# A change to a kernel

A Trainium2 kernel in raw Bass. Each change is traced through the code before it is run; then its result is given, and at the end why.

## The inputs

From the reference program:

~~~python
kernel_name = 'mk_vit_tower_d1_tok_img256_r4_1b7fe9'
~~~

The reference program's inputs, by name, type and shape:

~~~text
x: float32 [16, 64, 128, 64]
L0_tok_W: float32 [64, 1152]
L0_attn_Wk: float32 [64, 64]
L0_attn_Wq: float32 [64, 64]
L0_attn_Wv: float32 [64, 64]
L0_attn_Wlr: float32 [64, 1]
L0_attn_blr: float32 [1]
L0_attn_Ws: float32 [2, 64, 64]
L0_attn_bs: float32 [2, 64]
L0_ffn_route_id: int32 [64]
L0_ffn_Wi: float32 [128, 64]
L0_ffn_bi: float32 [128]
L0_ffn_Wr: float32 [2, 16, 128, 128]
L0_ffn_br: float32 [2, 16, 128]
L0_ffn_Ws: float32 [2, 1, 128, 128]
L0_ffn_bs: float32 [2, 1, 128]
L0_ffn_Wo: float32 [64, 128]
L0_ffn_bo: float32 [64]
~~~

## The kernel

This version passes the check below. Parts that the changes do not touch are left out, as marked.

~~~python
from contextlib import ExitStack
import numpy as np
import concourse.bass as bass
from concourse import mybir
F32 = mybir.dt.float32
# ... lines 6 to 11 stand in the diff
NP = T // STRIDE
NJ = NP // 2
COLS = NJ * V
TILES = COLS // 128
HALF = STRIDE // 2
HID, EXPERTS, LAYERS = 128, 16, 2
GROUPS = 4
GV = V // GROUPS
GC = NP * GV
XW = 2 * D + 1
WE = HID + 1
LR, WD, MAX_ALR, ADAM_EPS, LN_EPS = 1e-3, 0.01, 0.1, 1e-8, 1e-5
PACK = [
# ... lines 25 to 33 stand in the diff
for _name, _w in PACK:
    AT[_name] = (_at, _at + _w)
    _at += _w
PACKED = _at
# ... lines 38 to 48 left out
        for parity, (part, f) in enumerate((EVEN[n], ODD[n])):
# ... lines 50 to 55 left out
FRONT = 4
def steps(eng, lag, unroll, step, front=FRONT, done=0):
    for i in range(done, front):
        step(i, i % unroll)
    with eng.Fori(0, (B - front) // unroll) as n:
        for k in range(unroll):
            step(n * unroll + front + k, (front + k) % unroll)
    for i in range(B, B + lag):
        step(i, i % unroll)
def real(c, n=B):
    return not isinstance(c, int) or 0 <= c < n
def since(c, first):
    return not isinstance(c, int) or c >= first
def tower(nc, x, tokw, pack, experts, route, out):
    ctx = ExitStack()
    with ctx:
        def sb(name, shape, dt=F32):
            return ctx.enter_context(nc.sbuf_tensor(name, shape, dt))
        def sem(name):
            return ctx.enter_context(nc.semaphore(name))
        hT = sb("hT", [128, B * COLS])
        xT = sb("xT", [128, B * COLS])
# ... lines 78 to 85 left out
        t_at = p_at + 2 * ROUNDS * HALF * D
        tails = xT[:, t_at:t_at + 2 * ROUNDS * D].rearrange("p (f o) -> p f o", o=D)
        patch_w = sb("patch_w", [128, HALF, 3, D])
        patch_end = sb("patch_end", [128, 2 * D])
        z_w = sb("z_w", [128, 2, 128])
# ... lines 91 to 101 stand in the diff
        params = sb("params", [128, 130])
# ... lines 103 to 109 stand in the diff
            a = arena[:, at[0]:at[0] + n]
            at[0] += n
            if len(shape) == 2:
                return a.rearrange("p (a b) -> p a b", b=shape[1])
            if len(shape) == 3:
                return a.rearrange("p (a b c) -> p a b c", b=shape[1], c=shape[2])
# ... lines 116 to 125 stand in the diff
        at[0] = 0
# ... lines 127 to 136 stand in the diff
        wr = rows[:, e0:e1].rearrange("p (l e n) -> p l e n", l=LAYERS, n=WE)
        e2 = e1 + LAYERS * 2 * GROUPS * WE
        assert e2 <= B * TILES * 2 * XW
        wuse = rows[:, e1:e2].rearrange("p (l s n) -> p l s n", l=LAYERS, n=WE)
        rows3 = rows[:, :].rearrange("p (t n) -> p t n", n=XW)
        bank = [ctx.enter_context(nc.psum_tensor(f"bank{n}", [128, COLS], F32)) for n in range(8)]
        def by(ap, n):
            return ap.rearrange("p (a n) -> p a n", n=n)
        x_in = [sem("x_in0"), sem("x_in1")]
# ... lines 146 to 155 stand in the diff
        m0_done, c0_done, m1_done, c1_done, ss_done, dd_done, dz1_done = (
            sem(n) for n in ("m0_done", "c0_done", "m1_done", "c1_done", "ss_done", "dd_done", "dz1_done"))
        back_done, dy_done, dz0_done, s0t_done, s0t_out, dz1t_done, dz1t_out, dz0t_done, dz0t_out = (
# ... lines 159 to 179 stand in the diff
            return tensor[:, bass.ds(c * n, n)]
        def h2_of(k):
            return h2[:, k // 2].rearrange("p j (b v) -> p b j v", b=2)[:, k % 2]
        block = ctx.enter_context(nc.Block())
        @block.sync
        def _(sp):
            def load_x(i, k):
                if since(i, 2):
                    sp.wait_ge(even_done, i - 1)
# ... lines 189 to 199 left out
            sp.wait_ge(gw_done, B)
            sp.dma_start(rows[:, e0:e1], experts).then_inc(wr_in, 16)
            def store(p, s, row):
                sp.wait_ge(out_added, 2 * p + 2)
                sp.dma_start(out_rows[bass.ds(row, 128), :], outs[:, s]).then_inc(out_dma[s], 16)
            with sp.Fori(0, B // 4) as n:
                for s in range(2):
                    store(2 * n + s, s, n * 256 + s * 128)
            for s in range(2):
                sp.wait_ge(out_dma[s], 16 * (B // 4))
        @block.tensor
# ... lines 211 to 221 stand in the diff
                    pe.wait_ge(x_in[k], 16 * (i - k) + 32)
                    if since(i, 2):
                        pe.wait_ge(added, i - 1)
                    xm = xb[:, k].rearrange("p (j o) (t v) -> p j o t v", o=2, t=HALF)
                    for t in (0, HALF - 1, *range(1, HALF - 1)):
                        lhs = patch_w[:, t, 0:2].rearrange("p a b -> p (a b)")
                        if t < HALF - 1:
                            last = mm(P_ODD[k][:, :], lhs, xm[:, :, 1, t], start=(t == 0), stop=(t == HALF - 2))
                        else:
                            mm(P_ODD[k][:, 0:COLS - V], lhs, xm[:, 0:NJ - 1, 1, t], start=False, stop=False,
                               skip_group_check=True)
                            mm(P_ODD[k][:, COLS - V:], patch_end[:, :], xm[:, NJ - 1, 1, t], start=False,
                               stop=False, skip_group_check=True)
# ... lines 235 to 243 stand in the diff
                    for t in range(HALF):
# ... lines 245 to 264 stand in the diff
            def learn(i, k):
                other = 1 - k
                if real(i):
                    pe.wait_ge(stored, i + 1)
                    if since(i, 1):
                        pe.wait_ge(t0_done, i)
                    mm(A_Z0[:, :], z_w[:, 0], cols(xT, i), start=True, stop=True).then_inc(z0_done, 1)
                if real(i - 1):
                    if since(i, 2):
                        pe.wait_ge(s0t_out, i - 1)
                    for t in range(TILES):
                        tile = slice(128 * t, 128 * t + 128)
                        last = tr(A_S0T[:, tile], s0[:, other, tile], w["ident"])
                    last.then_inc(s0t_done, 1)
                if real(i):
                    if since(i, 1):
                        pe.wait_ge(dd_done, i)
                    mm(A_D[:, :], d_w[:, :], cols(xT, i), start=True, stop=True).then_inc(d_done, 1)
                if real(i - 2):
# ... lines 284 to 286 left out
                    for t in range(TILES):
                        tile = slice(128 * t, 128 * t + 128)
                        last = tr(A_DZ0T[:, tile], dz0[:, k, tile], w["ident"])
                    last.then_inc(dz0t_done, 1)
                if real(i):
# ... lines 292 to 295 left out
                    mm(A_Z1[:, :], w["w1_bd"], s0[:, k], start=False, stop=True).then_inc(z1_done, 1)
                if real(i - 2):
# ... lines 298 to 300 left out
                    for t in range(2 * TILES):
                        first = isinstance(i, int) and i == 2 and t == 0
                        final = isinstance(i, int) and i == B + 1 and t == 2 * TILES - 1
                        last = mm(A_G[:, 0:XW], dzt[:, k, t], cols(rows, (i - 2) * 2 * TILES + t, XW),
                                  start=first, stop=final, skip_group_check=True)
                    last.then_inc(gw_done, 1)
                if real(i - 1):
# ... lines 308 to 310 left out
                    mm(A_BACK[:, :], w["w1t_bd"], c1[:, other], start=True, stop=True).then_inc(back_done, 1)
                    if since(i, 2):
                        pe.wait_ge(dz1t_out, i - 1)
                    for t in range(TILES):
                        tile = slice(128 * t, 128 * t + 128)
                        last = tr(A_DZ1T[:, tile], c1[:, other, tile], w["ident"])
                    last.then_inc(dz1t_done, 1)
            for i in range(2):
# ... lines 319 to 325 stand in the diff
            mm(A_Z1[:, 128:129], w["spread0"], grad_s[:, 128:129], start=True, stop=True)
            mm(A_Z1[:, 129:130], w["spread1"], grad_s[:, 128:129], start=True, stop=True)
            pe.wait_ge(learn_dve, 2)
            mm(A_Z1[:, 0:64], w["grad0"], gradt_s[:, 0:64], start=True, stop=True)
            mm(A_Z1[:, 64:128], w["grad1"], gradt_s[:, 64:128], start=True, stop=True).then_inc(learn_pe, 1)
            pe.wait_ge(learn_dve, 8)
            mm(A_D[:, 0:D], w["wqt_dd"][0:64], params[0:64, 0:D], start=True, stop=True).then_inc(learn_pe, 1)
            pe.wait_ge(learn_dve, 12)
            def retrieve(i, k):
                other = 1 - k % 2
                if real(i):
                    if since(i, 2):
                        pe.wait_ge(p0_done, i - 1)
                    mm(R_Z0[k % 2][:, :], r_w[:, :], cols(xT, i), start=True, stop=True).then_inc(rz0_done, 1)
                    if since(i, 2):
                        pe.wait_ge(y1_done, i - 1)
                    mm(R_Q[k % 2][:, :], w["wq_bd"], cols(xT, i), start=True, stop=True).then_inc(rq_done, 1)
                if real(i - 1):
                    pe.wait_ge(y1_done, i)
                    if since(i, 2):
                        pe.wait_ge(p1_done, i - 1)
                    mm(R_Z1[:, :], n1_bd[:, :], y1[:, other], start=True, stop=True).then_inc(rz1_done, 1)
                if k % 2 == 1 and since(i, 3):
                    pe.wait_ge(h2_done, i - 1)
                    if since(i, 5):
                        pe.wait_ge(h2t_out, i - 3)
                    pair = ((k - 3) % 4) // 2
                    for q in range(2):
                        for j in range(NJ // 2):
# ... lines 355 to 388 stand in the diff
                        pe.wait_ge(hF_ready, 2 * i - 4)
                    for b in range(2):
                        pe.wait_ge(h0_ready, 2 * i - 3 + b)
                        for g in range(2 * b, 2 * b + 2):
# ... lines 393 to 403 stand in the diff
                        for g in range(2 * b, 2 * b + 2):
# ... lines 405 to 411 stand in the diff
            act.wait_ge(setup_pe, 1)
# ... lines 413 to 443 stand in the diff
                other = 1 - k
                if real(i):
                    act.wait_ge(z0_done, i + 1)
# ... lines 447 to 452 left out
                    f(s0[:, k], A_Z0[:, :], ACT.Silu, bias=w["b0_dd"]).then_inc(s0_done, 1)
                    f(c0[:, k], A_Z0[:, :], ACT.Tanh, bias=half_b[:, 0:1], scale=0.5).then_inc(t0_done, 1)
# ... lines 455 to 458 left out
                if real(i):
                    act.wait_ge(z1_done, i + 1)
                    if since(i, 2):
                        act.wait_ge(c1_done, i - 1)
                        act.wait_ge(dz1t_done, i - 1)
                    f(s1[:, k], A_Z1[:, :], ACT.Silu, bias=w["b1_dd"]).then_inc(s1_done, 1)
# ... lines 465 to 471 stand in the diff
                other = 1 - k
                if real(i):
                    act.wait_ge(rz0_done, i + 1)
                    if since(i, 2):
                        act.wait_ge(y1_done, i - 1)
                    f(p0[:, k], R_Z0[k][:, :], ACT.Silu, bias=params[:, 128:129]).then_inc(p0_done, 1)
                if real(i - 1):
                    act.wait_ge(rz1_done, i)
                    if since(i, 3):
# ... lines 481 to 487 stand in the diff
                first, second = 2 * par, 2 * (1 - par)
                if real(i - 2):
                    if since(i, 3):
                        act.wait_ge(l1_done, 2 * i - 4)
                    for b in range(2):
# ... lines 493 to 503 stand in the diff
                    for b in range(2):
                        act.wait_ge(l1_done, 2 * i - 3 + b)
                        for g in range(2 * b, 2 * b + 2):
# ... lines 507 to 517 stand in the diff
                    for b in range(2):
                        act.wait_ge(l2_done, 2 * i - 3 + b)
                        for g in range(2 * b, 2 * b + 2):
                            src = E_H[first + b][:, (g % 2) * GC:(g % 2 + 1) * GC]
                            dst = hidF[:, ((k + 2) % 4) // 2].rearrange("p (j r) (b g v) -> p b g r j v", r=2, b=2, g=GROUPS)
                            last = f(dst[:, par, g], src.rearrange("p (r j v) -> p r j v", r=2, v=GV), ACT.Relu,
                                     bias=wuse[:, 1, par * GROUPS + g, HID:WE])
                        last.then_inc(hF_ready, 1)
            steps(act, 2, 4, route_experts, 2 * FRONT)
# ... lines 527 to 532 stand in the diff
               coef[:, :, 0:HALF].to_broadcast(wide), ALU.mult).then_inc(folded, 1)
            n = ROUNDS // 2
            while n:
                dve.wait_ge(folded, 1 + (ROUNDS // 2 // n).bit_length() - 1)
                tt(terms[:, 0:n], terms[:, 0:n], terms[:, n:2 * n], ALU.add).then_inc(folded, 1)
# ... lines 538 to 543 left out
            tt(patch_end[:, D:], even_sum[:, HALF - 1], odd_sum[:, HALF - 1], ALU.add).then_inc(folded, 1)
# ... lines 545 to 547 left out
            tt(patch_end[64:, D:], patch_end[64:, D:], tails[64:, 0], ALU.add).then_inc(folded, 1)
# ... lines 549 to 552 left out
            ts(route_f[:, 2], route_f[:, 0], float(EXPERTS), -1.0, ALU.subtract, ALU.mult).then_inc(route_step, 1)
            dve.wait_ge(route_step, 3)
            stt(route_f[:, 3], route_f[:, 0], float(EXPERTS), route_f[:, 1], ALU.is_lt, ALU.mult).then_inc(route_step, 1)
            dve.wait_ge(route_step, 4)
            tt(route_f[:, 1], route_f[:, 2], route_f[:, 3], ALU.mult).then_inc(route_step, 1)
            dve.wait_ge(route_step, 5)
            ts(route_ix[:], route_f[:, 1], -1.0, float(EXPERTS), ALU.mult, ALU.add).then_inc(route_step, 1)
# ... lines 560 to 580 stand in the diff
                    return tt(dzt[:, half[0], :, half[1] * D:(half[1] + 1) * D], by(src[:, :], D),
                              alr[:, bass.ds(c * 2 * TILES, 2 * TILES), :].to_broadcast([128, 2 * TILES, D]), ALU.mult)
                def twice_derivative(s, c, made, done):
                    stt(c[:, k], s[:, k], 1.0, c[:, k], ALU.subtract, ALU.mult).then_inc(made, 1)
                    dve.wait_ge(made, i + 1)
                    return stt(c[:, k], s[:, k], 1.0, c[:, k], ALU.add, ALU.subtract).then_inc(done, 1)
# ... lines 587 to 596 left out
                if real(i - 1):
                    dve.wait_ge(back_done, i)
                    dve.wait_ge(dz1_done, i)
                    stt(dd[:, other], A_BACK[:, :], 0.5, dd[:, other], ALU.mult, ALU.add).then_inc(dy_done, 1)
                if real(i):
                    dve.wait_ge(d_done, i + 1)
                    dve.wait_ge(ss_done, i + 1)
                    tt(dd[:, k], A_D[:, :], dd[:, k], ALU.add).then_inc(dd_done, 1)
# ... lines 605 to 630 left out
            nc.vector.reciprocal(adam[:, 2], adam[:, 1]).then_inc(learn_dve, 1)
            dve.wait_ge(learn_dve, 6)
            stt(adam[:, 0], adam[:, 0], LR, adam[:, 2], ALU.mult, ALU.mult).then_inc(learn_dve, 1)
            dve.wait_ge(learn_dve, 7)
            stt(params[:, :], old, 1.0 - LR * WD, adam[:, 0], ALU.mult, ALU.add).then_inc(learn_dve, 1)
            dve.wait_ge(learn_dve, 8)
            for h in range(2):
                part, at_h = slice(64 * h, 64 * h + 64), slice(64 * h, 64 * h + 64)
                nc.vector.tensor_copy(n1_bd[part, at_h], params[part, 64:128]).then_inc(learn_dve, 1)
            dve.wait_ge(learn_pe, 3)
            for h in range(2):
                part, at_h = slice(64 * h, 64 * h + 64), slice(64 * h, 64 * h + 64)
                nc.vector.tensor_copy(r_w[part, at_h], A_D[part, 0:D]).then_inc(learn_dve, 1)
            def retrieve(i, k):
                par = k % 2
                if real(i):
                    dve.wait_ge(rq_done, i + 1)
                    dve.wait_ge(p0_done, i + 1)
                    if since(i, 2):
                        dve.wait_ge(rz1_done, i - 1)
                        dve.wait_ge(h2_done, i - 1)
                    tt(y1[:, par], R_Q[par][:, :], p0[:, par], ALU.add).then_inc(y1_done, 1)
                if real(i - 1):
                    dve.wait_ge(hs_done, i)
# ... lines 655 to 694 stand in the diff
            while n:
# ... lines 696 to 702 stand in the diff
            nc.gpsimd.memset(odd_s[:, :, COLS - V:], 0.0)
            pool.wait_ge(w_in, 16)
            ts(half_b[:, 0:2], W[:, AT["b0_dd"][0]:AT["b1_dd"][1]], 0.5, 0.0, ALU.mult, ALU.add)
            ts(half_b[:, 2:3], w["blr"], 0.5, 0.0, ALU.mult, ALU.add)
            tt(d_w[:, :], w["wk_bd"], w["wv_bd"], ALU.subtract)
            for name in ("ws0", "ws1"):
                last = tt(w[name][:, 0:HID], w[name][:, 0:HID], w["ident"], ALU.add)
# ... lines 710 to 719 stand in the diff
                    pool.wait_ge(s1_done, i + 1)
                    if since(i, 2):
                        pool.wait_ge(dz0_done, i - 1)
                    tt(dd[:, k], s0[:, k], s1[:, k], ALU.add).then_inc(ss_done, 1)
                if real(i - 1):
# ... lines 725 to 728 left out
                    tt(dz0[:, other], dd[:, other], c0[:, other], ALU.mult).then_inc(dz0_done, 1)
            steps(pool, 1, 2, learn)
            def retrieve(i, k):
                par = k % 2
                if real(i - 1):
                    pool.wait_ge(p1_done, i)
# ... lines 735 to 745 stand in the diff
                if real(i):
                    if since(i, 2):
                        pool.wait_ge(l2_done, 2 * i - 2)
                        pool.wait_ge(hF_ready, 2 * i - 2)
                    for g in range(GROUPS):
                        e = pool.value_load(route_ix[0:1, bass.ds(i * GROUPS + g, 1)], min_val=0, max_val=EXPERTS)
                        for l, name in enumerate(("ws0", "ws1")):
# ... lines 753 to 758 stand in the diff
        return np.asarray(inputs[name])
    eye, zero = np.eye(64, dtype=np.float32), np.zeros((64, 64), np.float32)
    def bd(a):
        return np.block([[a, zero], [zero, a]])
    def down(a):
        return np.concatenate([a, a], 0)
# ... lines 765 to 784 stand in the diff
def kernel(**inputs):
    import concourse.bacc as bacc
    from concourse.bass_utils import run_bass_kernel_spmd
    tokw = np.asarray(inputs["L0_tok_W"]).reshape(D, 2, 9, C)
# ... lines 789 to 808 left out
~~~

## The check

Each version is built for the chip and then run in the instruction-level simulator with its race detector on. The run must end, and the outputs must be finite and agree with the reference within bounds. A version can fail by a data race, a semaphore race, a deadlock, NaN or inf, wrong values, a read of memory that it has not written, or a refusal by the build. The simulator fills memory that was never written with NaN and refuses most reads of bytes that still belong to an earlier tile.

## Change 1, to the kernel above

~~~diff
--- before.py
+++ after.py
@@ -6,6 +6,7 @@
 I32 = mybir.dt.int32
 ALU = mybir.AluOpType
 ACT = mybir.ActivationFunctionType
+AX = mybir.AxisListType
 B, C, T, V = 16, 64, 128, 64
 D = 64
 PATCH, STRIDE = 16, 8
@@ -25,9 +26,9 @@
     ("wk_bd", 128), ("wv_bd", 128), ("wq_bd", 128), ("w1_bd", 128), ("w1t_bd", 128),
     ("wkt_dd", 128), ("wqt_dd", 128), ("grad0", 128), ("grad1", 128),
     ("w0_dd", 64), ("w1_dd", 64), ("b0_dd", 1), ("b1_dd", 1),
-    ("wlr", 2), ("blr", 1), ("wit_dd", 128), ("bi", 1),
+    ("wlr_row", 64), ("blr", 1), ("wi0", 128), ("wi1", 128), ("bi", 1),
     ("ws0", WE), ("ws1", WE), ("wot", 64), ("bo", 64),
-    ("ident", 128), ("center", 128), ("mean", 128), ("spread0", 128), ("spread1", 128),
+    ("ident", 128), ("spread0", 128), ("spread1", 128),
 ]
 AT = {}
 _at = 0
@@ -91,11 +92,11 @@
         d_w = sb("d_w", [128, 128])
         r_w = sb("r_w", [128, 128])
         n1_bd = sb("n1_bd", [128, 128])
-        wi_p = sb("wi_p", [128, 2, 128])
         logit = sb("logit", [128, B * TILES * 2])
         alr = sb("alr", [128, B * TILES * 2, 1])
         half_b = sb("half_b", [128, 3])
         eps = sb("eps", [128, 1])
+        stats = sb("stats", [128, 4, 2, NP])
         grad_s = sb("grad_s", [128, XW])
         gradt_s = sb("gradt_s", [128, 128])
         adam = sb("adam", [128, 3, 130])
@@ -103,7 +104,7 @@
         route_sb = sb("route_sb", [1, B * GROUPS], I32)
         route_f = sb("route_f", [1, 4, B * GROUPS])
         route_ix = sb("route_ix", [1, B * GROUPS], I32)
-        arena = sb("arena", [128, 13 * 1024])
+        arena = sb("arena", [128, 14 * 1024])
         at = [0]
         def scratch(*shape):
             n = int(np.prod(shape))
@@ -116,10 +117,7 @@
             return a
         xb = scratch(2, 2 * NJ, HALF * V)
         odd_s = scratch(2, COLS)
-        sq = scratch(2, COLS)
-        std = scratch(2, COLS)
-        rstd = scratch(2, COLS)
-        xh = scratch(2, COLS)
+        h_new, cen, sq, xh, xlr = (scratch(2, COLS) for _ in range(5))
         at[0] = 0
         s0, c0, s1, c1, dd, dz0 = (scratch(2, COLS) for _ in range(6))
         dzt = scratch(2, 2 * TILES, 2 * D)
@@ -127,10 +125,11 @@
         p0, p1, hs, y1 = (scratch(2, COLS) for _ in range(4))
         h2 = scratch(2, NJ, 2 * V)
         at[0] = 0
-        sq2, std2, rstd2, x2 = (scratch(2, COLS) for _ in range(4))
+        x2 = scratch(2, NJ, 2 * V)
+        outs = scratch(2, NP * D)
         hid0, hid1 = (scratch(NP * V) for _ in range(2))
+        cen2, sq2, xh2 = (scratch(NP, D) for _ in range(3))
         hidF = scratch(2, NP, 2 * V)
-        outs = scratch(2, NP * D)
         resid = rows[:, 0:B // 2 * NP * D]
         e0 = B // 2 * NP * D
         e1 = e0 + LAYERS * (EXPERTS + 1) * WE
@@ -146,10 +145,13 @@
         w_in, tokw_in, wr_in, route_in = sem("w_in"), sem("tokw_in"), sem("wr_in"), sem("route_in")
         zeroed, folded, setup_pe, setup_act, setup_pool = (
             sem(n) for n in ("zeroed", "folded", "setup_pe", "setup_act", "setup_pool"))
-        odd_done, even_done, odd_out, added, centred, squared, var_done, rooted, rstd_done = (
-            sem(n) for n in ("odd_done", "even_done", "odd_out", "added", "centred", "squared",
-                             "var_done", "rooted", "rstd_done"))
-        normed, stored, turned, turned_out = (sem(n) for n in ("normed", "stored", "turned", "turned_out"))
+        odd_done, even_done, odd_out, added, turned, summed, centred, squared = (
+            sem(n) for n in ("odd_done", "even_done", "odd_out", "added", "turned", "summed",
+                             "centred", "squared"))
+        sq_summed, rooted, rate_done, normed, in_rows, xlr_done, logit_done, back_turned, stored = (
+            sem(n) for n in ("sq_summed", "rooted", "rate_done", "normed", "in_rows", "xlr_done",
+                             "logit_done", "back_turned", "stored"))
+        kept = sem("kept")
         alr_t, alr_done, tail_done = sem("alr_t"), sem("alr_done"), sem("tail_done")
         z0_done, d_done, z1_done, s0_done, t0_done, s1_done, t1_done = (
             sem(n) for n in ("z0_done", "d_done", "z1_done", "s0_done", "t0_done", "s1_done", "t1_done"))
@@ -159,21 +161,23 @@
             sem(n) for n in ("back_done", "dy_done", "dz0_done", "s0t_done", "s0t_out", "dz1t_done",
                              "dz1t_out", "dz0t_done", "dz0t_out"))
         gw_done, learn_pe, learn_dve = sem("gw_done"), sem("learn_pe"), sem("learn_dve")
-        rz0_done, rq_done, rz1_done, p0_done, p1_done, hs_done, y1_done, h2_done, h2_stored = (
+        rz0_done, rq_done, rz1_done, p0_done, p1_done, hs_done, y1_done, h2_done = (
             sem(n) for n in ("rz0_done", "rq_done", "rz1_done", "p0_done", "p1_done", "hs_done",
-                             "y1_done", "h2_done", "h2_stored"))
+                             "y1_done", "h2_done"))
         h2t_done, h2t_out = sem("h2t_done"), sem("h2t_out")
-        c2_done, sq2_done, v2_done, std2_done, rstd2_done, x2_done = (
-            sem(n) for n in ("c2_done", "sq2_done", "v2_done", "std2_done", "rstd2_done", "x2_done"))
+        summed2, centred2, squared2, sq_summed2, rooted2, rate2_done, normed2, turned2, biased = (
+            sem(n) for n in ("summed2", "centred2", "squared2", "sq_summed2", "rooted2", "rate2_done",
+                             "normed2", "turned2", "biased"))
+        x2_done = sem("x2_done")
         in_done, l1_done, l2_done, h0_ready, h1_ready, hF_ready = (
             sem(n) for n in ("in_done", "l1_done", "l2_done", "h0_ready", "h1_ready", "hF_ready"))
         wo_done, out_added, wuse_ready, route_step = (
             sem(n) for n in ("wo_done", "out_added", "wuse_ready", "route_step"))
         out_dma = [sem("out_dma0"), sem("out_dma1")]
-        P_ODD, P_EVEN, P_C, P_V, P_T, P_L = bank[0:2], bank[2], bank[3:5], bank[5], bank[6], bank[7]
+        P_ODD, P_EVEN, P_H, P_X, P_W = bank[0:2], bank[2], bank[3], bank[5], bank[7]
         A_Z0, A_Z1, A_D, A_BACK, A_S0T, A_DZ1T, A_DZ0T, A_G = bank
         R_Z0, R_Q, R_Z1, R_T = bank[0:2], bank[2:4], bank[4], bank[5:7]
-        E_H, E_C, E_V, E_O = bank[0:4], bank[4], bank[5], bank[6:8]
+        E_O, E_X, E_H = bank[0:2], bank[2:4], bank[4:8]
         xs = x.rearrange("b c (m h t) v -> b h c m (t v)", h=2, t=HALF)
         out_rows = out.rearrange("b (v n) d -> (b v) (n d)", n=NP)
         def cols(tensor, c, n=COLS):
@@ -211,11 +215,9 @@
         def _(pe):
             mm, tr = nc.tensor.matmul, nc.tensor.transpose
             pe.wait_ge(w_in, 16)
-            mm(P_L[:, 0:64], w["wkt_dd"][0:64], w["w0_dd"][0:64], start=True, stop=True)
-            mm(P_L[:, 64:128], w["wkt_dd"][0:64], w["w1_dd"][0:64], start=True, stop=True)
-            mm(P_L[:, 128:256], w["center"], w["wit_dd"], start=True, stop=True).then_inc(setup_pe, 1)
+            mm(P_W[:, 0:64], w["wkt_dd"][0:64], w["w0_dd"][0:64], start=True, stop=True)
+            mm(P_W[:, 64:128], w["wkt_dd"][0:64], w["w1_dd"][0:64], start=True, stop=True).then_inc(setup_pe, 1)
             pe.wait_ge(folded, SUMS + 2)
-            pe.wait_ge(setup_act, 1)
             def tokenize(i, k):
                 k = k % 2
                 if real(i):
@@ -235,9 +237,18 @@
                     last.then_inc(odd_done, 1)
                 if real(i - 1):
                     pe.wait_ge(added, i)
-                    if since(i, 3):
-                        pe.wait_ge(normed, i - 2)
-                    mm(P_C[1 - k][:, :], w["center"], cols(hT, i - 1), start=True, stop=True).then_inc(centred, 1)
+                    if since(i, 2):
+                        pe.wait_ge(centred, i - 1)
+                    for t in range(TILES):
+                        last = tr(P_H[:, 128 * t:128 * t + 128], h_new[:, 1 - k, 128 * t:128 * t + 128], w["ident"])
+                    last.then_inc(turned, 1)
+                if real(i - 2):
+                    pe.wait_ge(normed, i - 1)
+                    if since(i, 3):
+                        pe.wait_ge(stored, i - 2)
+                    for t in range(TILES):
+                        last = tr(P_X[:, 128 * t:128 * t + 128], xh[:, k, 128 * t:128 * t + 128], w["ident"])
+                    last.then_inc(back_turned, 1)
                 if real(i):
                     if since(i, 1):
                         pe.wait_ge(odd_out, i)
@@ -245,20 +256,6 @@
                         last = mm(P_EVEN[:, :], patch_w[:, t, 1:3].rearrange("p a b -> p (a b)"),
                                   xm[:, :, 0, t], start=(t == 0), stop=(t == HALF - 1))
                     last.then_inc(even_done, 1)
-                if real(i - 1):
-                    pe.wait_ge(squared, i)
-                    if since(i, 2):
-                        pe.wait_ge(rooted, i - 1)
-                    mm(P_V[:, :], w["mean"], sq[:, 1 - k], start=True, stop=True).then_inc(var_done, 1)
-                if real(i - 2):
-                    pe.wait_ge(normed, i - 1)
-                    if since(i, 3):
-                        pe.wait_ge(turned_out, i - 2)
-                    for t in range(TILES):
-                        tile = xh[:, k, 128 * t:128 * t + 128]
-                        tr(P_T[:, 128 * t:128 * t + 128], tile, w["ident"])
-                        last = mm(P_L[:, 2 * t:2 * t + 2], tile, w["wlr"], start=True, stop=True)
-                    last.then_inc(turned, 1)
             steps(pe, 1, 2, tokenize)
             pe.wait_ge(added, B)
             pe.wait_ge(setup_pool, 1)
@@ -319,7 +316,8 @@
                 learn(i, i)
                 if i == 0:
                     tokenize(B + 1, 1)
-                    pe.wait_ge(turned_out, B)
+                    pe.wait_ge(stored, B)
+                    pe.wait_ge(setup_act, 1)
             steps(pe, 2, 2, learn, done=2)
             pe.wait_ge(learn_dve, 1)
             tr(A_Z0[:, 0:128], grad_s[:, 0:128], w["ident"]).then_inc(learn_pe, 1)
@@ -355,34 +353,38 @@
                             last = tr(R_T[q][:, 128 * j:128 * j + 128], h2[:, pair, q * NJ // 2 + j], w["ident"])
                         last.then_inc(h2t_done, 1)
             steps(pe, 2, 4, retrieve)
-            pe.wait_ge(h2_stored, B)
             pe.wait_ge(h2t_out, B)
             def route_experts(i, k):
                 par = k % 2
                 first, second = 2 * par, 2 * (1 - par)
                 if real(i - 2):
-                    pe.wait_ge(x2_done, i - 1)
+                    pe.wait_ge(x2_done, i - 1 + par)
                     if since(i, 3):
                         pe.wait_ge(h1_ready, 2 * i - 4)
-                    xv = x2[:, par].rearrange("p (j g v) -> p g j v", g=GROUPS, v=GV)
+                    xv = x2[:, (k + 2) % 4 // 2].rearrange("p j (b g v) -> p b g j v", b=2, v=GV)[:, par]
                     for b in range(2):
                         hv = E_H[first + b][:, :].rearrange("p (g r j v) -> p r g j v", g=2, r=2, v=GV)
                         for r in range(2):
-                            last = mm(hv[:, r], wi_p[:, r], xv[:, 2 * b:2 * b + 2], start=True, stop=True)
+                            last = mm(hv[:, r], w[f"wi{r}"], xv[:, 2 * b:2 * b + 2], start=True, stop=True)
                         last.then_inc(in_done, 1)
-                if real(i):
-                    if since(i, 1):
-                        pe.wait_ge(sq2_done, i)
-                    mm(E_C[:, :], w["center"], cols(hT, i), start=True, stop=True).then_inc(c2_done, 1)
-                if par == 0 and since(i, 4):
-                    pe.wait_ge(hF_ready, 2 * i - 4)
+                if par == 1 and real(i):
+                    pe.wait_ge(normed2, (i + 1) // 2)
+                    if since(i, 3):
+                        pe.wait_ge(x2_done, i - 1)
+                    for j in range(NJ):
+                        tile = xh2[:, 2 * j:2 * j + 2].rearrange("p a b -> p (a b)")
+                        last = tr(E_X[j // 4][:, j % 4 * 128:(j % 4 + 1) * 128], tile, w["ident"])
+                        if j % 4 == 3:
+                            last.then_inc(turned2, 1)
+                if since(i, 4):
+                    if par == 0:
+                        pe.wait_ge(hF_ready, 2 * i - 4)
                     if since(i, 6):
-                        pe.wait_ge(out_added, i - 4)
-                    for n in range(NP):
-                        last = mm(E_O[n // NJ][:, n % NJ * D:(n % NJ + 1) * D], hidF[:, k // 2, n], w["wot"],
+                        pe.wait_ge(out_added, i - 5)
+                    for n in range(NJ):
+                        last = mm(E_O[par][:, n * D:(n + 1) * D], hidF[:, (k - par) // 2, NJ * par + n], w["wot"],
                                   start=True, stop=True)
-                        if n % NJ == NJ - 1:
-                            last.then_inc(wo_done, 1)
+                    last.then_inc(wo_done, 1)
                 if real(i - 2):
                     pe.wait_ge(wuse_ready, i - 1)
                     if since(i, 3):
@@ -393,11 +395,6 @@
                             last = mm(E_H[second + b][:, (g % 2) * GC:(g % 2 + 1) * GC], wuse[:, 0, par * GROUPS + g, 0:HID],
                                       hid0[:, g * GC:(g + 1) * GC], start=True, stop=True)
                         last.then_inc(l1_done, 1)
-                if real(i):
-                    pe.wait_ge(sq2_done, i + 1)
-                    if since(i, 1):
-                        pe.wait_ge(std2_done, i)
-                    mm(E_V[:, :], w["mean"], sq2[:, par], start=True, stop=True).then_inc(v2_done, 1)
                 if real(i - 2):
                     for b in range(2):
                         pe.wait_ge(h1_ready, 2 * i - 3 + b)
@@ -405,7 +402,7 @@
                             last = mm(E_H[first + b][:, (g % 2) * GC:(g % 2 + 1) * GC], wuse[:, 1, par * GROUPS + g, 0:HID],
                                       hid1[:, g * GC:(g + 1) * GC], start=True, stop=True)
                         last.then_inc(l2_done, 1)
-            steps(pe, 3, 4, route_experts, 2 * FRONT)
+            steps(pe, 4, 4, route_experts, 2 * FRONT)
         @block.scalar
         def _(act):
             f = nc.scalar.activation
@@ -413,31 +410,32 @@
             act.wait_ge(zeroed, 1)
             for h in range(2):
                 part = slice(64 * h, 64 * h + 64)
-                f(z_w[part, :, 64 * h:64 * h + 64], by(P_L[part, 0:128], 64), ACT.Copy)
-                last = f(wi_p[part, h], P_L[part, 128:256], ACT.Copy)
+                last = f(z_w[part, :, 64 * h:64 * h + 64], by(P_W[part, 0:128], 64), ACT.Copy)
             last.then_inc(setup_act, 1)
             def tokenize(i, k):
                 other = 1 - k
                 if real(i - 1):
                     act.wait_ge(centred, i)
                     if since(i, 3):
-                        act.wait_ge(var_done, i - 2)
-                    f(sq[:, other], P_C[other][:, :], ACT.Square).then_inc(squared, 1)
+                        act.wait_ge(sq_summed, i - 2)
+                    f(sq[:, other], cen[:, other], ACT.Square).then_inc(squared, 1)
+                if real(i - 2):
+                    act.wait_ge(back_turned, i - 1)
+                    f(cols(xT, i - 2), P_X[:, :], ACT.Copy).then_inc(stored, 1)
+                if real(i - 1):
+                    act.wait_ge(sq_summed, i)
+                    f(stats[:, 2, other, 0:NJ], stats[:, 1, other, 0:NJ], ACT.Sqrt, bias=eps[:, 0:1], scale=1 / D
+                      ).then_inc(rooted, 1)
+                if real(i - 2):
+                    act.wait_ge(normed, i - 1)
+                    f(rows3[:, bass.ds((i - 2) * 2 * TILES, 2 * TILES), 0:D], by(xh[:, k], D), ACT.Copy
+                      ).then_inc(in_rows, 1)
                 if real(i):
                     act.wait_ge(even_done, i + 1)
                     if since(i, 2):
                         act.wait_ge(added, i - 1)
                     f(odd_s[0:64, k], P_EVEN[0:64, :], ACT.Copy)
                     f(odd_s[64:128, k, 0:COLS - V], P_EVEN[64:128, V:], ACT.Copy).then_inc(odd_out, 1)
-                if real(i - 1):
-                    act.wait_ge(var_done, i)
-                    if since(i, 3):
-                        act.wait_ge(rstd_done, i - 2)
-                    f(std[:, other], P_V[:, :], ACT.Sqrt, bias=eps[:, 0:1]).then_inc(rooted, 1)
-                if real(i - 2):
-                    act.wait_ge(turned, i - 1)
-                    f(rows3[:, bass.ds((i - 2) * 2 * TILES, 2 * TILES), 0:D], by(P_T[:, :], D), ACT.Copy)
-                    f(cols(logit, i - 2, 2 * TILES), P_L[:, 0:2 * TILES], ACT.Copy).then_inc(turned_out, 1)
             act.wait_ge(setup_pool, 1)
             steps(act, 1, 2, tokenize)
             def learn(i, k):
@@ -465,7 +463,7 @@
                     f(c1[:, k], A_Z1[:, :], ACT.Tanh, bias=half_b[:, 1:2], scale=0.5).then_inc(t1_done, 1)
             learn(0, 0)
             tokenize(B + 1, 1)
-            act.wait_ge(turned_out, B)
+            act.wait_ge(logit_done, B)
             f(alr[:, :, 0], logit[:, :], ACT.Tanh, bias=half_b[:, 2:3], scale=0.5).then_inc(alr_t, 1)
             steps(act, 1, 2, learn, done=1)
             def retrieve(i, k):
@@ -481,7 +479,6 @@
                         act.wait_ge(hs_done, i - 2)
                     f(p1[:, other], R_Z1[:, :], ACT.Silu, bias=params[:, 129:130]).then_inc(p1_done, 1)
             steps(act, 1, 2, retrieve)
-            act.wait_ge(h2_stored, B)
             act.wait_ge(h2t_done, B)
             def route_experts(i, k):
                 par = k % 2
@@ -493,11 +490,11 @@
                         act.wait_ge(in_done, 2 * i - 3 + b)
                         f(hid0[:, b * COLS:(b + 1) * COLS], E_H[first + b][:, :], ACT.Relu, bias=w["bi"]
                           ).then_inc(h0_ready, 1)
-                if real(i):
-                    act.wait_ge(c2_done, i + 1)
-                    if since(i, 2):
-                        act.wait_ge(v2_done, i - 1)
-                    f(sq2[:, par], E_C[:, :], ACT.Square).then_inc(sq2_done, 1)
+                if par == 0 and real(i):
+                    act.wait_ge(centred2, i // 2 + 1)
+                    if since(i, 2):
+                        act.wait_ge(sq_summed2, i // 2)
+                    f(sq2, cen2, ACT.Square).then_inc(squared2, 1)
                 if real(i - 2):
                     if since(i, 3):
                         act.wait_ge(l2_done, 2 * i - 4)
@@ -507,11 +504,16 @@
                             last = f(hid1[:, g * GC:(g + 1) * GC], E_H[second + b][:, (g % 2) * GC:(g % 2 + 1) * GC],
                                      ACT.Relu, bias=wuse[:, 0, par * GROUPS + g, HID:WE])
                         last.then_inc(h1_ready, 1)
-                if real(i):
-                    act.wait_ge(v2_done, i + 1)
-                    if since(i, 2):
-                        act.wait_ge(rstd2_done, i - 1)
-                    f(std2[:, par], E_V[:, :], ACT.Sqrt, bias=eps[:, 0:1]).then_inc(std2_done, 1)
+                if par == 0 and real(i):
+                    act.wait_ge(sq_summed2, i // 2 + 1)
+                    f(stats[:, 2, 0], stats[:, 1, 0], ACT.Sqrt, bias=eps[:, 0:1], scale=1 / D).then_inc(rooted2, 1)
+                if par == 1 and real(i):
+                    for q in range(2):
+                        act.wait_ge(turned2, i + q)
+                        if since(i, 5):
+                            act.wait_ge(in_done, 2 * i - 6)
+                        f(x2[:, k // 2, q * NJ // 2:(q + 1) * NJ // 2].rearrange("p a b -> p (a b)"), E_X[q][:, :],
+                          ACT.Copy).then_inc(x2_done, 1)
                 if real(i - 2):
                     if since(i, 6):
                         act.wait_ge(wo_done, i - 4 - par)
@@ -527,6 +529,9 @@
         @block.vector
         def _(dve):
             tt, stt, ts = nc.vector.tensor_tensor, nc.vector.scalar_tensor_tensor, nc.vector.tensor_scalar
+            reduce = nc.vector.tensor_reduce
+            def each(a):
+                return a.rearrange("p (n o) -> p n o", o=1).to_broadcast([128, a.shape[1], D])
             dve.wait_ge(tokw_in, 16)
             wide = [128, 2 * ROUNDS, HALF, D]
             tt(terms.rearrange("p n s k o -> p (n s) k o"), freq_w.to_broadcast(wide),
@@ -560,21 +565,45 @@
             dve.wait_ge(setup_pool, 1)
             def tokenize(i, k):
                 other = 1 - k
+                if real(i - 1):
+                    total, sq_total, root, rate = (stats[:, n, other, 0:NJ] for n in range(4))
+                    tokens = by(P_H[:, :], D)
+                    dve.wait_ge(turned, i)
+                    if since(i, 3):
+                        dve.wait_ge(centred, i - 2)
+                    reduce(total, tokens, AX.X, ALU.add).then_inc(summed, 1)
+                    dve.wait_ge(summed, i)
+                    if since(i, 3):
+                        dve.wait_ge(squared, i - 2)
+                        dve.wait_ge(normed, i - 2)
+                    stt(by(cen[:, other], D), each(total), -1 / D, tokens, ALU.mult, ALU.add).then_inc(centred, 1)
+                if real(i - 2):
+                    dve.wait_ge(xlr_done, i - 1)
+                    reduce(cols(logit, i - 2, 2 * TILES), by(xlr[:, k], D), AX.X, ALU.add).then_inc(logit_done, 1)
+                if real(i - 1):
+                    dve.wait_ge(squared, i)
+                    if since(i, 3):
+                        dve.wait_ge(rooted, i - 2)
+                    reduce(sq_total, by(sq[:, other], D), AX.X, ALU.add).then_inc(sq_summed, 1)
+                    dve.wait_ge(rooted, i)
+                    if since(i, 3):
+                        dve.wait_ge(normed, i - 2)
+                    nc.vector.reciprocal(rate, root).then_inc(rate_done, 1)
+                    dve.wait_ge(rate_done, i)
+                    dve.wait_ge(centred, i)
+                    if since(i, 3):
+                        dve.wait_ge(back_turned, i - 2)
+                        dve.wait_ge(in_rows, i - 2)
+                        dve.wait_ge(xlr_done, i - 2)
+                    tt(by(xh[:, other], D), by(cen[:, other], D), each(rate), ALU.mult).then_inc(normed, 1)
                 if real(i):
                     dve.wait_ge(odd_done, i + 1)
                     dve.wait_ge(odd_out, i + 1)
-                    tt(cols(hT, i), P_ODD[k][:, :], odd_s[:, k], ALU.add).then_inc(added, 1)
-                if real(i - 1):
-                    dve.wait_ge(rooted, i)
-                    if since(i, 3):
-                        dve.wait_ge(normed, i - 2)
-                    nc.vector.reciprocal(rstd[:, other], std[:, other]).then_inc(rstd_done, 1)
-                    dve.wait_ge(rstd_done, i)
-                    if since(i, 3):
-                        dve.wait_ge(turned, i - 2)
-                        dve.wait_ge(stored, i - 2)
-                    tt(xh[:, other], P_C[other][:, :], rstd[:, other], ALU.mult).then_inc(normed, 1)
-            steps(dve, 1, 2, tokenize)
+                    if since(i, 2):
+                        dve.wait_ge(turned, i - 1)
+                        dve.wait_ge(kept, i - 1)
+                    tt(h_new[:, k], P_ODD[k][:, :], odd_s[:, k], ALU.add).then_inc(added, 1)
+            steps(dve, 2, 2, tokenize)
             def learn(i, k):
                 other = 1 - k
                 def turned_out_of(src, c, half):
@@ -655,40 +684,51 @@
                     dve.wait_ge(y1_done, i)
                     if since(i, 5):
                         dve.wait_ge(h2t_done, i - 4 + par)
-                        dve.wait_ge(h2_stored, i - 4)
                     tt(h2_of((k - 1) % 4), by(hs[:, 1 - par], V), by(y1[:, 1 - par], V), ALU.add).then_inc(h2_done, 1)
                 if par == 1 and since(i, 3):
                     for q in range(2):
                         dve.wait_ge(h2t_done, i - 2 + q)
-                        tt(by(cols(resid, i - 3 + q), D), by(R_T[q][:, :], D),
-                           w["bo"].rearrange("p (a n) -> p a n", a=1).to_broadcast([128, NJ, D]), ALU.add
-                           ).then_inc(h2t_out, 1)
+                        nc.vector.tensor_copy(cols(resid, i - 3 + q), R_T[q][:, :]).then_inc(h2t_out, 1)
             steps(dve, 2, 4, retrieve)
-            dve.wait_ge(h2_stored, B)
             dve.wait_ge(h2t_out, B)
             def route_experts(i, k):
                 par = k % 2
-                if real(i):
-                    dve.wait_ge(std2_done, i + 1)
-                    if since(i, 2):
-                        dve.wait_ge(x2_done, i - 1)
-                    nc.vector.reciprocal(rstd2[:, par], std2[:, par]).then_inc(rstd2_done, 1)
-                    dve.wait_ge(rstd2_done, i + 1)
-                    if since(i, 2):
-                        dve.wait_ge(in_done, 2 * i - 2)
-                    tt(x2[:, par], cols(hT, i), rstd2[:, par], ALU.mult).then_inc(x2_done, 1)
-                if par == 0 and since(i, 4):
-                    s = k // 2
-                    if since(i, 8):
+                if par == 0 and real(i):
+                    n = i // 2
+                    total, sq_total, root, rate = (stats[:, m, 0] for m in range(4))
+                    tokens = cols(resid, n, NP * D).rearrange("p (n d) -> p n d", d=D)
+                    if since(i, 2):
+                        dve.wait_ge(centred2, n)
+                    reduce(total, tokens, AX.X, ALU.add).then_inc(summed2, 1)
+                    dve.wait_ge(summed2, n + 1)
+                    if since(i, 2):
+                        dve.wait_ge(normed2, n)
+                    stt(cen2, each(total), -1 / D, tokens, ALU.mult, ALU.add).then_inc(centred2, 1)
+                if since(i, 4):
+                    s = (k - par) // 2
+                    if par == 0 and since(i, 8):
                         dve.wait_ge(out_dma[s], 4 * i - 16 - 8 * s)
-                    for q in range(2):
-                        dve.wait_ge(wo_done, i - 3 + q)
-                        tt(outs[:, s, q * COLS:(q + 1) * COLS], E_O[q][:, :], cols(resid, i - 4 + q), ALU.add
-                           ).then_inc(out_added, 1)
-            steps(dve, 3, 4, route_experts, 2 * FRONT)
+                    dve.wait_ge(wo_done, i - 3)
+                    if par == 0:
+                        dve.wait_ge(biased, (i - 2) // 2)
+                    tt(outs[:, s, par * COLS:(par + 1) * COLS], E_O[par][:, :], cols(resid, i - 4), ALU.add
+                       ).then_inc(out_added, 1)
+                if par == 0 and real(i):
+                    dve.wait_ge(squared2, n + 1)
+                    reduce(sq_total, sq2, AX.X, ALU.add).then_inc(sq_summed2, 1)
+                    dve.wait_ge(rooted2, n + 1)
+                    nc.vector.reciprocal(rate, root).then_inc(rate2_done, 1)
+                    dve.wait_ge(rate2_done, n + 1)
+                    dve.wait_ge(centred2, n + 1)
+                    if since(i, 2):
+                        dve.wait_ge(turned2, i)
+                    tt(xh2, cen2, each(rate), ALU.mult).then_inc(normed2, 1)
+            steps(dve, 4, 4, route_experts, 2 * FRONT)
         @block.gpsimd
         def _(pool):
             tt, ts = nc.gpsimd.tensor_tensor, nc.gpsimd.tensor_scalar
+            def across(row, n):
+                return row.rearrange("p (a d) -> p a d", a=1).to_broadcast([128, n, D])
             pool.wait_ge(tokw_in, 16)
             tt(tails, freq_w[:, :, 0], coef[:, :, HALF].to_broadcast([128, 2 * ROUNDS, D]), ALU.mult).then_inc(tail_done, 1)
             n = ROUNDS
@@ -696,7 +736,7 @@
                 pool.wait_ge(tail_done, 1 + (ROUNDS // n).bit_length() - 1)
                 tt(tails[:, 0:n], tails[:, 0:n], tails[:, n:2 * n], ALU.add).then_inc(tail_done, 1)
                 n //= 2
-            for buffer in (z_w, r_w, n1_bd, wi_p):
+            for buffer in (z_w, r_w, n1_bd):
                 last = nc.gpsimd.memset(buffer[:], 0.0)
             last.then_inc(zeroed, 1)
             nc.gpsimd.memset(eps[:], LN_EPS)
@@ -710,10 +750,16 @@
             last.then_inc(setup_pool, 1)
             nc.gpsimd.memset(rows3[:, :, 2 * D:], 1.0).then_inc(setup_pool, 1)
             def tokenize(i, k):
-                if real(i):
-                    pool.wait_ge(normed, i + 1)
-                    nc.gpsimd.tensor_copy(cols(xT, i), xh[:, k]).then_inc(stored, 1)
-            steps(pool, 0, 2, tokenize)
+                other = 1 - k
+                if real(i):
+                    pool.wait_ge(added, i + 1)
+                    nc.gpsimd.tensor_copy(cols(hT, i), h_new[:, k]).then_inc(kept, 1)
+                if real(i - 1):
+                    pool.wait_ge(normed, i)
+                    if since(i, 3):
+                        pool.wait_ge(logit_done, i - 2)
+                    tt(by(xlr[:, other], D), by(xh[:, other], D), across(w["wlr_row"], NJ), ALU.mult).then_inc(xlr_done, 1)
+            steps(pool, 1, 2, tokenize)
             def learn(i, k):
                 other = 1 - k
                 if real(i):
@@ -735,11 +781,7 @@
                     if since(i, 3):
                         pool.wait_ge(h2_done, i - 2)
                     tt(hs[:, 1 - par], cols(hT, i - 1), p1[:, 1 - par], ALU.add).then_inc(hs_done, 1)
-                if real(i - 2):
-                    pool.wait_ge(stored, B)
-                    pool.wait_ge(h2_done, i - 1)
-                    nc.gpsimd.tensor_copy(by(cols(hT, i - 2), V), h2_of((k - 2) % 4)).then_inc(h2_stored, 1)
-            steps(pool, 2, 4, retrieve)
+            steps(pool, 1, 2, retrieve)
             pool.wait_ge(wr_in, 16)
             pool.wait_ge(route_step, 6)
             def route_experts(i, k):
@@ -753,6 +795,10 @@
                             last = tt(wuse[:, l, k * GROUPS + g], wr[:, l, bass.ds(e, 1)].rearrange("p o n -> p (o n)"),
                                       w[name], ALU.add)
                     last.then_inc(wuse_ready, 1)
+                if k % 2 == 1:
+                    pool.wait_ge(centred2, (i + 1) // 2)
+                    pair = cols(resid, (i - 1) // 2, NP * D).rearrange("p (n d) -> p n d", d=D)
+                    tt(pair, pair, across(w["bo"], NP), ALU.add).then_inc(biased, 1)
             steps(pool, 0, 2, route_experts)
 def packed(inputs):
     def f(name):
@@ -765,20 +811,21 @@
     wk, wq, wv, w1 = f("L0_attn_Wk"), f("L0_attn_Wq"), f("L0_attn_Wv"), f("L0_attn_Ws")[1]
     wlr = f("L0_attn_Wlr")
     ws, bs = f("L0_ffn_Ws"), f("L0_ffn_bs")
-    third = np.full((64, 64), 1.0 / D, np.float32)
+    wi = f("L0_ffn_Wi")
     parts = {
         "wk_bd": bd(wk), "wv_bd": bd(wv), "wq_bd": bd(wq), "w1_bd": bd(w1), "w1t_bd": bd(w1.T),
         "wkt_dd": np.block([[wk.T, wk.T], [zero, zero]]), "wqt_dd": np.block([[wq.T, wq.T], [zero, zero]]),
         "grad0": np.block([[wk, wk], [zero, zero]]), "grad1": np.block([[wk, wk], [eye, eye]]),
         "w0_dd": down(f("L0_attn_Ws")[0]), "w1_dd": down(w1),
         "b0_dd": down(f("L0_attn_bs")[0][:, None]), "b1_dd": down(f("L0_attn_bs")[1][:, None]),
-        "wlr": np.block([[wlr, zero[:, :1]], [zero[:, :1], wlr]]),
+        "wlr_row": np.tile(wlr.T, (128, 1)),
         "blr": np.tile(f("L0_attn_blr")[None, :], (128, 1)),
-        "wit_dd": down(f("L0_ffn_Wi").T), "bi": f("L0_ffn_bi")[:, None],
+        "wi0": np.concatenate([wi.T, 0 * wi.T], 0), "wi1": np.concatenate([0 * wi.T, wi.T], 0),
+        "bi": f("L0_ffn_bi")[:, None],
         "ws0": np.concatenate([ws[0, 0].T, bs[0, 0][:, None]], 1),
         "ws1": np.concatenate([ws[1, 0].T, bs[1, 0][:, None]], 1),
         "wot": f("L0_ffn_Wo").T, "bo": np.tile(f("L0_ffn_bo")[None, :], (128, 1)),
-        "ident": np.eye(128, dtype=np.float32), "center": bd(eye - third), "mean": bd(third),
+        "ident": np.eye(128, dtype=np.float32),
         "spread0": np.block([[eye, eye], [zero, zero]]), "spread1": np.block([[zero, zero], [eye, eye]]),
     }
     return np.ascontiguousarray(np.concatenate([parts[n] for n, _ in PACK], 1))
~~~

### Trace

1. Hunks in order.
- AX alias. PACK swaps `wlr` and `wit_dd` for `wlr_row` (64), `wi0`, `wi1`, and drops `center`, `mean`.
- `wi_p` goes and `stats` [128,4,2,NP] arrives. The arena grows to 14*1024, with new scratch layouts for tokenize and route.
- Semaphores are renamed; banks become P_H=3, P_X=5, P_W=7, E_O=0:2, E_X=2:4, E_H=4:8.
- PE: transposes replace the centre and mean matmuls. ACT: Square from `cen`, copies to `xT` and `rows`, and Sqrt on `stats`.
- DVE: reductions, `cen`, `xh`, `h_new`. Pool: `kept`, `xlr`, `biased`.
- Route phase: layer norm on `resid` in token layout, one pair of batches per even step.

2. Shapes. T=128 and STRIDE=8 give NP=16, NJ=8, COLS=512, TILES=4, and B=16. In tokenize, `h_new`, `cen`, `sq`, `xh`, `xlr` take 1024 floats each, 5120 in total. `xb` is 2*16*256=8192 and `odd_s` 1024. The sum is 14336 = 14*1024, so it fits exactly. Route: `x2` 2*8*128=2048, `outs` 2048, `hid0` and `hid1` 2048, three of 1024 = 3072, `hidF` 2*16*128=4096. The sum is 13312, which fits. The arena gains 4 KiB per partition. PACK loses 2+128+128+128 and gains 64+256, a net -66 floats; `wi_p` frees 256 floats and `stats` adds 128. The net growth is 1024-66-256+128=830 floats, about 3.2 KiB. The total cannot be formed from the printed lines.

3. Setup. ACT writes `z_w` from P_W after `setup_pe`. P_W is bank 7, and tokenize no longer uses bank 7. A_G is also bank 7 and is first written in `learn` at i=2. PE waits `setup_act` after `tokenize(B + 1, 1)` at i=0, but `learn(0, 0)` comes first and reads `z_w[:, 0]`. What orders that read? ACT issues the `z_w` activations before all of tokenize, and `learn(0,0)` on PE waits `stored, 1`. Before that PE waited `added, B`, which depends on DVE and on `odd_out, 16` from ACT. ACT is a strict FIFO and those increments fire at completion of later ACT instructions, so the `z_w` copies have completed in engine order. Does the race detector accept a later instruction's completion on the same in-order engine? In the same file, `f(odd_s[0:64, k], ...)` carries no increment and only its successor does, and `last.then_inc(setup_act, 1)` covers two copies. The same form covers `z_w`. Next, `setup_pool`: PE waits it before `learn`.

4. PE tokenize, trip i=0. `xb[0]` goes to P_ODD[0], then P_EVEN with `even_done`=1. Trip i=1: odd, then `added, 1`, then transpose of `h_new[0]` into bank 3 with `turned`=1; the wait `centred, i-1` starts at i=2. P_H is single: DVE reads it in `reduce` and `stt`, and `centred` comes after both. At i=2 PE waits `centred, 1`. P_X at i=2: waits `normed, 1` and reads `xh[k=0]`, which is batch 0. At i=3 it waits `stored, 1`. Sound.

5. P_ODD[k] reuse at i=2 waits `added, 1`. P_EVEN at i=1 waits `odd_out, 1`. ACT `odd_out` at i waits `even_done, i+1` and `added, i-1` for reuse of `odd_s[k]`. DVE's `h_new[k]` at i waits `turned, i-1` and `kept, i-1`, covering batch i-2. Sound. Is `xb` still guarded? Line `pe.wait_ge(added, i - 1)` stays, and the sync side waits `even_done`.

6. Deadlock in tokenize at trip i. ACT order: Square(i-1), copy(i-2), Sqrt(i-1), rows(i-2), odd(i). DVE order: sum and centre(i-1), logit(i-2), sq_sum(i-1), recip, xh(i-1), added(i). PE order: odd(i), turn(i-1), back(i-2), even(i). DVE at i needs `turned, i`, which needs `added, i` from the previous DVE trip. `centred` → ACT Square; ACT copy(i-2) needs `back_turned, i-1`, where PE needs `normed, i-1` from DVE's previous trip. Then `sq_summed, i` needs DVE's `logit` step, where `xlr_done, i-1` needs `normed, i-1` and Pool order. Pool at trip i: `kept` waits `added, i+1`, then `xlr(i-1)`. DVE's wait for `xlr_done, i-1` is Pool's trip i-1, which needs `added, i`, already met. Then `added` at i needs `kept, i-1`, met by trip i-2. No cycle.

7. Lag. DVE runs `steps(dve, 2, 2, tokenize)`: i=17 does `logit` for batch 15. ACT runs `steps(act, 1, 2, tokenize)`, so trips to 16; then `learn(0, 0)` and `tokenize(B + 1, 1)`, the same as PE. ACT `learn(0,0)` waits `z0_done, 1`, and PE issues `learn(0,0)` before its tokenize(17); PE at `learn(0,0)` then waits for `s0_done` from ACT, which is issued. The z1 matmul needs s0 and ACT's s1 waits on it. PE `learn(0,0)` also does the D matmul into bank 2, where P_EVEN was last read through `odd_out, 16`, waited by `added, 16`. A_Z1 is bank 1: P_ODD, read until `added, 16`. A_Z0 is bank 0.

8. `learn(0,0)` overwrites arena space while tokenize batch 15 is still alive. `learn` layout: `s0` 0-1023, `c0` -2047, `s1` -3071, `c1` -4095, `dd` -5119, `dz0` -6143, `dzt` 2*8*128=2048 -8191. Tokenize: `xb` 0-8191, `odd_s` 8192-9215, then `h_new` onward above 9216. The `learn` buffers stop at 8192 (`xb`), so `xh`, `xlr` and `cen` are untouched. PE's final `xb` read precedes `even_done, 16`, which `odd_out` and `added` follow. ACT's `s0` write follows `z0_done`, after PE issue order. Pool's `dd` comes after `s1_done`. Sound.

9. Banks at that point: PE tokenize(17) writes P_X, bank 5, which is A_DZ1T; its first learn use is at i=1. PE waits `stored, B` after i=0. A_BACK is bank 3 = P_H: used at i=1, and last read by DVE `centred, 16`. `stored, 16` needs `normed, 16`, made after `centred`. A_S0T is bank 4, unused before. Sound.

10. `rows` and `alr`. ACT in-order `in_rows, 16` is issued at tokenize(17), before later ACT work. The gradient matmul reads `rows` at i=2, with waits in left-out lines on `dzt`, which needs `alr`, whose tanh is issued on ACT after rows(15). `alr` waits `logit_done, B`: DVE's trip 17 makes it, before DVE's `learn`. Sound. `rows[..., D:2D]` is written by the s0t copy in left-out lines.

11. `hT` is now written by Pool only (`kept`), and read by Pool's `hs` in retrieve. Pool reading what Pool wrote: Pool's own wait on `dz0_done` in `learn` lies between, and covers the `hT` writes before it. Does any other engine read `hT`? Route's uses were removed. Before tokenize, `xT` holds `tails` and terms; Pool's first `hT` write waits `added, 1`, which follows PE's wait on `folded, SUMS + 2`. The DVE fold reads of `tails` precede that. ACT's `xT` write follows `back_turned`. Sound.

12. Correctness of `xh`. `h_new` is (o,d) x (j,v). The transpose gives rows (j%2, v) and columns (tile, o, d). `by(..., D)` is 8 groups of 64 = NJ. Sum, centre, square, `Sqrt(scale*sum+eps)`, reciprocal, and multiply give the layer norm. `rows` XW=129 per (tile, half), 8 groups. The new `each(total)` takes `a.shape[1]`=8, legal. `stt` reads one PSUM operand (`tokens`) and `each(total)` as SBUF. `wlr.T` is 1x64, tiled to [128,64], and `across(w["wlr_row"], NJ)` matches.

13. `stats` lifetimes: total is written at i, its last reader being `centred`(i-2). `rate` waits `normed, i-2`. `root` is written by ACT at i-1 after `sq_summed, i`. Must the reciprocal of i-2 be finished? `sq_summed, i` is a DVE completion after `rate_done, i-2` was waited on DVE. Sound. `sq` by ACT waits `sq_summed, i-2`. `cen` waits `normed, i-2` and `squared, i-2`.

14. Retrieve. Arena: `p0`, `p1`, `hs`, `y1` 0-4095, `h2` 2*8*128 → shape scratch(2, NJ, 2V)=2048, to 6143. Resid is `h2` transposed, without `bo`; PE waits `h2t_out, B`. `resid` covers `rows[:, 0:8*1024]`; `cols(resid, i-3+q)` is 512 wide, with 16 of them.
- R_T[q] holds columns j in {q*4..}, each [ (b v), d-pair ] by (o d): token n=2j+o. Pair n of `cols(resid, n, 1024)` has 16 tokens of 64. Consistent.

15. Route, even i, DVE: pair n=i//2; i=0 → 0, i=2 → 1. When i is the symbolic `n * unroll + front + k`, is `i // 2` allowed? Trips in `steps(..., 4, 4, route_experts, 8)` have `front`=8 with symbolic i = 4n+8+k. `i // 2` on a loop expression: in retrieved passing code, is any `//` applied to a symbolic value? The printed lines show only `k // 2` and `n * 256`. Here `(i + 1) // 2` feeds wait values and `(i - 1) // 2` an address. The documentation of bass expressions says they are lowered to register operations; floor division by a power of two is not ruled out or confirmed. Pool uses the same with unroll 2.

16. Route centring versus `bo`. DVE trip 0: `summed2`=1, `centred2`=1. Pool's trip 1 waits `centred2, 1`, adds `bo` on pair 0, and `biased`=1. DVE trip i=4 waits `biased, (4-2)//2`=1, pair 0. i=6: `biased, 2`, pair 1. Correct. ACT's Square does not read `resid`. Pool's trip 1 before that does weights for i=1: `l2_done, 2i-2` waits start at i=2.

17. PE trip 1: `normed2, 1`, transposes into E_X (banks 2,3), `turned2`=2. ACT trip 1 waits `turned2, 1` and `2`, writes `x2[0]`, `x2_done`=2. PE trip 2 (batch 0, par=0): `x2_done, 1`. Batch 0's view `xv` uses all j, `[:, par]` over b, and `x2` half q=0 carries j 0-3 only. Does the matmul for par=0 need q=1? Its `xv[:, 2 * b:2 * b + 2]` is [p, g, j(8), v], j over all NJ=8. 8 of them, so yes. ACT's line `x2[:, k // 2, q * NJ // 2:(q + 1) * NJ // 2]` writes j 0-3 at q=0 (`x2_done`=1) and j 4-7 at q=1 (`x2_done`=2). PE trip 2 passes at 1 and has no other wait before its first matmul. The q=1 copy was cleared to start by `turned2, 2`, which PE itself gave in trip 1. Nothing orders that copy's write of j 4-7 before PE's read. It is an unordered write and read of the same SBUF bytes.

18. PE trip 3, par=1: `x2_done, i - 1 + par` is 3. ACT trip 1 leaves the count at 2. The third increment comes from ACT trip 3, which waits `turned2, 3`; PE makes that increment later in trip 3, behind the wait. A cycle follows: PE stops with `x2_done` at 2. It is certain, but one trip later than the read in step 17.

19. Remaining places. `wo_done`: i=4 gives 1, and DVE waits `i-3`=1. `out_added` at i=6 waits 2 for E_O[0], where 1 suffices, and DVE reaches 2 in trip 5. `outs` and store: 2 increments per pair, consistent with `2 * p + 2`. E_H first and second banks keep the old waits.

20. Weighing. Two faults come from one wait value. The unordered read at trip 2 lies on every schedule: after the first copy's increment PE is released while ACT's second 512-column copy still has to run. The hang at trip 3 is equally certain but later in simulated time. With the race detector on, the forecast is that the conflict on `x2` is reported first; a hang report is the alternative.

Verdict before the run: it fails with a data race (chance of passing: 3 in 100).

### Result

The version failed with a data race.

~~~text
RaceCondition: Single-core race (core 0)
WRITE(arena) without proper synchronization with prior op READ(arena) which is PE instruction #802, but this WRITE is only synchronized with PE instructions through #800.
Prior Instruction I-850 :  PE Matmult out=[dt.float32@bank4_set+128:[[512, 128], [256, 2], [1, 128]]] in=[dt.float32@arena_set:[[14336, 128], [16, 2], [128, 8], [1, 16]], dt.float32@W_set+1475:[[2374, 128], [1, 128]]] start_tensor_calc=True stop_tensor_calc=True tile_size=(128, 128) tile_position=(0, 0)  update:S[in_done]++1
Current Instruction I-1623 : ACT Activation wait:S[turned2]>=2 out=[dt.float32@arena_set+512:[[14336, 128], [1, 512]]] in=[dt.float32@bank3_set:[[512, 128], [1, 512]], 0, 1, 0] func=ActivationFunctionType.Copy  update:S[x2_done]++1
Prior Instruction Traceback:
  File
~~~

## Trying a fix

Step 17 found it: PE `Matmult` #802 signalling `in_done` reads all eight `j`, while the ACT copy with `turned2`>=2 writes `arena`+512, the second half. Step 18 shows the same offset hanging odd trips. The wait must count both copies: `i` on even trips, `i - 1` on odd ones.

~~~diff
--- before.py
+++ after.py
@@ -359,5 +359,5 @@
                 first, second = 2 * par, 2 * (1 - par)
                 if real(i - 2):
-                    pe.wait_ge(x2_done, i - 1 + par)
+                    pe.wait_ge(x2_done, i - par)
                     if since(i, 3):
                         pe.wait_ge(h1_ready, 2 * i - 4)
~~~

Trips 2 and 3 now both wait for 2, trips 4 and 5 for 4, and trips 16 and 17 for 16, the total. Those counts come from ACT's preceding odd trip, cleared by PE's own earlier `turned2`, so no cycle forms. The waits on `in_done`, `wo_done`, `out_added` and `biased` recount correctly. The remaining risk is a later route fault or wrong value that the early stop hid; a pass is likely. Chance of passing: 85 in 100.

The patched version passed the check.

The run confirms the one-line patch: `i - par` cures the race and the hang of step 18, and the check, which is not a chip, passed. It adds no more order than needed, since both batches of a pair read both halves of `x2`, and it gives up no part of the change. The hunks were tested together; none is proven alone. The printed lines show no second place with this slip.

## Why change 1 failed

The deciding rule comes from the code: both batches of a pair read all eight j of `x2`, and each half raises `x2_done` by one, so the reads of both trips of a pair must lie behind a wait for the pair's full count. Before the change, `x2` was written per batch by one instruction with one increment, and `pe.wait_ge(x2_done, i - 1)` covered it exactly.

A chip could compute wrong values in trip 2: engines run in parallel and synchronize only through semaphores, by the Trainium skill's architecture page ("Trainium Architecture — The Big Picture"). PE could multiply old arena bytes there, and by step 18 the kernel would then hang at trip 3, before any output is stored (not run).

The trace in hindsight. The forecast before the first run was right, and step 17 decided it.

Step 19 is false in "`out_added` at i=6 waits 2 for E_O[0], where 1 suffices, and DVE reaches 2 in trip 5". The changed line is `pe.wait_ge(out_added, i - 5)`, which waits for 1, reached in DVE trip 4.

Step 18's second fault, the wait for 3 at trip 3, follows from the code, though the run stopped at the race before it. The patched version waits for 2 there.

The doubt in step 15 about `//` on loop values is settled, since the patched version keeps those expressions and passed the check. Steps 7 and 10 rested partly on left-out lines.

To carry over. When one producer step starts to serve several consumer trips and signals once per part of its output, compute the consumer's wait for each of those trips and check that it covers every part its access pattern reads, and that it asks for no increment that depends on the consumer's own later work.
